# A change to a kernel

A Trainium2 kernel in raw Bass. Each change is traced through the code before it is run; then its result is given, and at the end why.

## The inputs

From the reference program:

~~~python
kernel_name = 'mk_decoder_preln_d2_seqx_r8_96b17c'
~~~

The reference program's inputs, by name, type and shape:

~~~text
x: float32 [4, 512, 128]
ctx_1024: float32 [4, 32, 128]
mask_1xSxS2_ff0: float32 [1, 512, 32]
mask_BxS2_bf0: bool [4, 32]
L0_attn_W_in: float32 [128, 4096]
L0_attn_b_in: float32 [4096]
L0_attn_W_out: float32 [1024, 128]
L0_attn_b_out: float32 [128]
L0_xattn_kernel_q: float32 [1, 1, 128, 128]
L0_xattn_kernel_k: float32 [1, 1, 128, 128]
L0_xattn_kernel_v: float32 [1, 1, 128, 128]
L0_xattn_bias_q: float32 [128]
L0_xattn_bias_k: float32 [128]
L0_xattn_bias_v: float32 [128]
L0_ffn_q_w: float32 [128, 128]
L0_ffn_q_b: float32 [128]
L0_ffn_k_w: float32 [128, 64]
L0_ffn_k_b: float32 [64]
L0_ffn_v_w: float32 [128, 64]
L0_ffn_v_b: float32 [64]
L0_ffn_o_w: float32 [128, 128]
L0_ffn_o_b: float32 [128]
L0_ffn_router_w: float32 [128, 8]
L0_ffn_router_b: float32 [8]
L0_ffn_w1: float32 [8, 128, 256]
L0_ffn_b1: float32 [8, 256]
L0_ffn_w2: float32 [8, 256, 128]
L0_ffn_b2: float32 [8, 128]
L1_attn_wq: float32 [128, 1024]
L1_attn_wk: float32 [128, 1024]
L1_attn_wv: float32 [128, 1024]
L1_attn_wo: float32 [1024, 128]
L1_attn_q_norm_w: float32 [1024]
L1_attn_k_norm_w: float32 [1024]
L1_xattn_Wq: float32 [128, 128]
L1_xattn_bq: float32 [128]
L1_xattn_Wkv: float32 [128, 256]
L1_xattn_bkv: float32 [256]
L1_xattn_Wout: float32 [128, 128]
L1_xattn_bout: float32 [128]
L1_ffn_w_gate: float32 [352, 128]
L1_ffn_w_up: float32 [352, 128]
L1_ffn_w_down: float32 [128, 352]
~~~

## The kernel

This version passes the check below. Parts that the changes do not touch are left out, as marked.

~~~python
from contextlib import ExitStack
import numpy as np
import concourse.bass as bass
from concourse import mybir
P = 128
B = 4
S = 512
QT = S // P
CK = 32
BANK = 512
BANKS = 8
H0, E0 = 16, 64
# ... lines 13 to 15 left out
HC, KPH, HDC = 16, 4, 8
GROUPS = HC // 4
# ... lines 18 to 27 left out
FI = 352
FCH = [(0, 128), (128, 128), (256, 96)]
BLK = 16
# ... lines 31 to 65 left out
def window_bias():
    slopes = (2.0 ** (-8.0 / HD1)) ** np.arange(HD1)
    out = np.zeros((3, P, HD1, P), np.float32)
    for kind, off in enumerate((0, 16, 80)):
# ... lines 70 to 97 left out
def out_key(v):
    return ("out0b", B - 1) if v >= EARLY else ("out0", v // PAIRS)
# ... lines 100 to 111 left out
def weighted_values_job(u, pool):
    return [(("PV", u), 1, [("h_done", u + 1)], pool)]
# ... lines 114 to 117 left out
def psum_jobs():
    jobs = []
    for b in range(B):
        jobs += ln_job(0, b, "A")
    jobs += [(("tb", 0), 1, [("bias_cols", 1)], "A")]
    def project_pair(u):
        return [(("K", u), 1, [("k_sb", u + 1), ("ksq", u + 1)], "A"), (("Q", u), 1, [("mq_scaled", u + 1), ("qsq", u + 1)], "A")]
    def project_values_and_gates(u):
        return [(("V", u), 1, [("v_sb", u + 1)], "A"), (("G", u), 1, [("g_sb", u + 1)], "A")]
    def query_norms(u):
        return [(("q2", u), 1, [("q2_sb", u + 1)], "A")]
    def key_norms(u):
        return [(("k2", u), 1, [("k2_sb", u + 1)], "A")]
    def scores(u, half):
        return [(("S", u, c), 1, [("guarded", 8 * u + c + 1)], "A") for c in range(4 * half, 4 * half + 4)]
    jobs += project_pair(0) + project_values_and_gates(0) + query_norms(0) + key_norms(0)
    for u in range(UNITS):
# ... lines 135 to 142 left out
        if u >= 1:
            jobs += weighted_values_job(u - 1, "PV" if u + 1 < UNITS else "cV4")
            jobs += row_sums_job(u - 1, "A" if u + 1 < UNITS else "cP")
        if after_batch(u, 3) is not None:
            jobs += ln_job(1, after_batch(u, 3), "A")
        if after_batch(u, 5) is not None:
            jobs += cross_queries_job(after_batch(u, 5), "A")
        if after_batch(u, 7) is not None:
            jobs += cross_scores_job(after_batch(u, 7), "A")
        if after_batch(u, 10) is not None:
            jobs += cross_out_job(after_batch(u, 10), "A")
        if after_batch(u, 13) is not None:
            jobs += ln_job(2, after_batch(u, 13), "A")
        if u == 4:
            jobs += [(("tb", 1), 1, [("bias_cols", 2)], "A"), (("xmask", 0), 1, [("mask_sb", 1)], "A"),
                     (("ctxT", 0), 1, [("ctxT_sb", 1)], "A")]
        if u == 6:
            jobs += [(("xk", 0), 1, [("xk_sb", 1)], "A"), (("xv", 0), 1, [("xv_sum", 1)], "A")]
        if u == 28:
            jobs += [(("tb", 2), 1, [("expand_cols", 1)], "A")]
        if u in (29, 30):
            jobs += [(("cQK", u - 29), 2, [("c_v32", 2 * (u - 29) + 2)], "A")]
        if u + 2 < UNITS:
            jobs += query_norms(u + 2) + key_norms(u + 2)
        if u >= 2 and (u - 2) % PAIRS == 0:
            b = (u - 2) // PAIRS
            jobs += [(("out0", b), 1, [("x_new", stream_no(0, b))] if b < B - 1 else [("x_part", 1)], "out0")]
# ... lines 170 to 183 left out
def stage_c_jobs():
    jobs = []
    def values_of(b):
        return [(("cV", b), 1, [("c_v", b + 1)], "cS")]
    def prepare(w):
        return (values_of(w // GROUPS) if w % GROUPS == 0 else []) + [(("cQK", w), 2, [("c_v32", 2 * w + 2)], "cP")]
    def maxima(n, j):
        return [(("cS", n, j), 1, [("c_max", 2 * n + j + 1)], "cS")]
    for n in range(CSTEPS + 20):
        if n < CSTEPS:
            jobs += maxima(n, 0)
        if 0 <= n - CLAG < CSTEPS:
            jobs += [(("cP", n - CLAG), 2, [("c_exp", n - CLAG + 1)], "cP")]
# ... lines 197 to 200 left out
        if at_window(n, 9) is not None:
            w = at_window(n, 9)
            folded = [("fold_bias", w - 3)] if w in BIAS_WINDOWS else [("folded_up", w - 7)] if w in UP_WINDOWS else []
            jobs += [(("cM", w), 1, [("c_qm", w + 1)] + folded, "cS")]
        if at_window(n, 14) is not None:
            jobs += [(("cV4", at_window(n, 14)), 1, [("c_aos", at_window(n, 14) + 1)], "cV4")]
        if at_window(n, 23) is not None:
            jobs += [(("cA", at_window(n, 23)), 1, [("c_ao", at_window(n, 23) + 1)], "cS")]
        if at_batch(n, 25) is not None:
            jobs += [(("cT", at_batch(n, 25)), 1, [("c_aot", at_batch(n, 25) + 1)], "cP")]
        if n == FOLD["turn"]:
            jobs += [(("foT", 0), 1, [("fold_turned", 1)], "cS")]
        if n == FOLD["router"]:
            jobs += [(("for", 0), 1, [("fold_router", 2)], "cS")]
        if at_batch(n, 27) is not None:
            jobs += [(("rt", at_batch(n, 27)), 1, [("r_logits", at_batch(n, 27) + 1)], "cS")]
        if n == TAIL["scores2"]:
            jobs += cross_scores_job(2, "cP")
        if n == TAIL["values0"]:
            jobs += values_of(0)
        if n == TAIL["sums31"]:
            jobs += weighted_values_job(UNITS - 1, "cV4") + row_sums_job(UNITS - 1, "cP")
        if n == TAIL["out2"]:
            jobs += cross_out_job(2, "cS")
        if n == TAIL["pieces"]:
            jobs += [(out_key(EARLY), 1, [("x_new", stream_no(0, 3))], "cS")]
        if n == TAIL["turn22"]:
            jobs += ln_job(2, 2, "cP")
        if n == TAIL["turn13"]:
            jobs += ln_job(1, 3, "cP")
        if n == TAIL["queries3"]:
            jobs += cross_queries_job(3, "cP")
        if n == TAIL["scores3"]:
            jobs += cross_scores_job(3, "cP")
        if n == TAIL["out3"]:
            jobs += cross_out_job(3, "cS")
        if n == TAIL["turn23"]:
            jobs += ln_job(2, 3, "cP")
# ... lines 239 to 243 left out
    for i in range(B * NE):
# ... lines 245 to 254 left out
        if b and e == 5:
            jobs += norm_jobs(b - 1, "all")
# ... lines 257 to 263 left out
def stage_d_jobs():
    jobs = [(("yt", 0, m), 1, [("xqk", m + 1)], "D") for m in range(2)]
    steps = B * len(TILES1)
    def start(n):
        b, ti = divmod(n, len(TILES1))
        out = []
        if ti == 0:
            for h in range(HD1):
                out += [(("dM", b, h), 1, [(("d_q", "d_k")[h % 2], HD1 // 2 * b + h // 2 + 1)], "D")]
            if b + 1 < B:
                out += [(("yt", b + 1, m), 1, [("xqk", 2 * (b + 1) + m + 1)], "D") for m in range(2)]
        return out + [(("dS", n), 2, [("d_biased", n + 1)], "D"), (("dV", n), 2, [("d_v", n + 1)], "D")]
    def finish(n):
        b, ti = divmod(n, len(TILES1))
        return [(("dO", b), 1, [("d_ot", b + 1)], "DO")] if ti == 0 else []
    def turn_out(b):
        return [(("out1", b), 1, [("x_new", 3 * B + b + 1)], "D")]
    jobs += start(0) + ln_job(3, B - 1, "D") + norm_jobs(B - 1, "D") + start(1)
    for n in range(steps):
        if n + 2 < steps:
# ... lines 284 to 288 left out
        if n >= 9 and (n - 4) % len(TILES1) == 0:
            jobs += ln_job(4, n // len(TILES1) - 1, "D")
        jobs += [(("dT", n), 2, [("d_pt", n + 1)], "D")]
    return jobs + finish(steps - 1) + turn_out(B - 1)
def stage_e_jobs():
    jobs = [(("eK", 0), 1, [("e_k", 1)])]
    jobs += [(("eV", b), 1, [("e_v4", b + 1)]) for b in range(B)]
    jobs += [(("ln", 4, B - 1), 1, [("xt_ready", 5 * B)])]
    jobs += [(("eQ", b), 1, [("e_q", b + 1)]) for b in range(B)]
    steps = B * QT
    def scores(n):
        return [(("eS", n), 1, [("e_biased", n + 1)])]
    def values(b):
        return [(("eO", b), 1, [("e_o", b + 1)])]
    def project_out(b):
        return [(("eX", b), 1, [("x_new", 4 * B + b + 1)])]
    def turn_quantized(b):
        return [(("fX", b), 1, [("f_x", b + 1)])]
    for n in range(4):
        jobs += scores(n)
    for n in range(steps):
        b, t = divmod(n, QT)
        if n + 4 < steps:
            jobs += scores(n + 4)
        jobs += [(("eT", n), 1, [("e_pt", n + 1)])]
        if t == 0 and b:
            jobs += values(b - 1)
        if t == 1 and b:
            jobs += project_out(b - 1)
        if t == 0 and b >= 2:
# ... lines 319 to 338 stand in the diff
    for key, size, read, *pool in jobs:
        name = pool[0] if pool else "all"
        at[name] += -at[name] % size
        k = POOLS[name][at[name] % len(POOLS[name])]
        waits = {}
        for j in range(k, k + size):
            for sem_name, value in user[j]:
                waits[sem_name] = max(waits.get(sem_name, 0), value)
            user[j] = read
        fulls[k] += 1
        placed[key] = (k, size, fulls[k], waits)
        at[name] += size
    return placed
def decoder_kernel(nc, a, out):
    places, n_consts = constant_places()
    placed = place_jobs(psum_jobs())
    with ExitStack() as ctx:
        def sb(name, shape, dt=F32):
            return ctx.enter_context(nc.sbuf_tensor(name, shape, dt))
        sems = {}
        def sem(name):
            if name not in sems:
                sems[name] = ctx.enter_context(nc.semaphore(name))
            return sems[name]
        PS = ctx.enter_context(nc.psum_tensor("PS", [P, BANKS, BANK], F32))
        full_sem = [ctx.enter_context(nc.semaphore(f"bank_full{k}")) for k in range(BANKS)]
        def bank(key):
            k, size = placed[key][:2]
            return PS[:, k, :] if size == 1 else PS[:, k:k + size, :]
        def full(eng, key):
            k, _, value, _ = placed[key]
            eng.wait_ge(full_sem[k], value)
# ... lines 371 to 374 left out
        ident = const("ident")
        identb = sb("identb", [P, P], BF16)
        X = sb("X", [P, B, QT, P])
# ... lines 378 to 392 left out
        for name, rows in (("L0_xattn_bias_q", 1), ("L0_xattn_bias_k", 1), ("L0_ffn_o_b", 1),
# ... lines 394 to 396 left out
            n += rows
# ... lines 398 to 417 left out
        QKROW = sb("QKROW", [1, 2 * GROUPS, P])
# ... lines 419 to 431 left out
        D, at = carve(0, [2, QT, 2, S])
# ... lines 433 to 473 left out
        for name, n in (("gate", 3 * P), ("up", 3 * P), ("down", FI)):
# ... lines 475 to 494 left out
        for shape in ([4, 32], [FI], [FI], [FI]):
# ... lines 496 to 521 left out
        WGU = flat_kvg[:, 2304:2304 + 2 * FI].rearrange("p (i n) -> p i n", i=2)
        WD = Wout[:, 0:3, :]
# ... lines 524 to 560 left out
        X_SCRATCH = []
        for at2 in (scores_at, at):
            scratch = []
            for shape in ([4, 2 * FI // BLK], [2 * FI], [2 * FI], [2 * FI]):
                t, at2 = carve(at2, shape)
                scratch.append(t)
            X_SCRATCH.append(scratch)
# ... lines 568 to 570 left out
        SG, at = carve(at, [2, 2, FI])
        HF, at = carve(at, [2, FI])
        HQ, at = carve(at, [2, 2, FI])
        HQT, at = carve(at, [2, 2, 3 * P])
        for name in ("d_weights_in", "bias_in", "e_weights_in", "gram_turned", "gram", "zy", "ss", "r_log",
                     "r_rms", "ym", "xqk", "d_q", "d_k", "d_biased", "d_v", "d_max", "d_exp", "d_norm", "d_pt",
                     "d_ot", "d_summed", "folded_weights", "folded_values", "folded_scores", "e_k", "e_v4", "e_vx", "e_kx", "e_ctx4", "e_q", "e_biased", "e_shift", "e_max",
                     "f_rounded", "f_added", "e_exp", "e_rc", "e_p", "e_pt", "e_o", "xb4", "mask_bias",
                     "f_weights_in", "f_wq", "f_w", "f_yq", "f_x", "f_silu", "f_h", "f_hq", "f_ht", "x_final"):
# ... lines 580 to 598 left out
        def turn_biases(pe, begin, done):
            pe.wait_ge(sem("expand_rows_in"), 16 * 48)
            o = begin(("tb", 2))
            for i in range(2 * GROUPS):
                mm = pe.transpose(o[:, i:i + 1], QKROW[:, i, :], ident[0:1, 0:1])
# ... lines 604 to 819 left out
        def scalar_c(act, rstd, xt_out, tail):
            def out_copy(w):
# ... lines 822 to 826 left out
                act.copy(AOS[:, w % 2], bank(("cV4", w))).then_inc(sem("c_aos"), 1)
            for n in range(CSTEPS + 21):
                m = n - CLAG
                if 0 <= m < CSTEPS:
# ... lines 831 to 833 left out
                    act.activation(PT[m % PT_SLOTS], bank(("cP", m)), ACT.Exp, scale=0.5).then_inc(sem("c_exp"), 1)
                if at_batch(n, 26) is not None:
                    b = at_batch(n, 26)
                    full(act, ("cT", b))
                    act.copy(XT[:, b], bank(("cT", b))).then_inc(sem("c_aot"), 1)
# ... lines 839 to 850 left out
            for m in range(2):
                full(act, ("gg", m))
                act.copy(GM[:, m, :], bank(("gg", m))[:, 0:P]).then_inc(sem("gram"), 1)
            for half in range(2):
                full(act, ("gn", half))
                act.copy(NVO1[:, 512 * half:512 * half + 512], bank(("gn", half))).then_inc(sem("folded_values"), 1)
            for b in range(B):
                full(act, ("rc", b))
                act.copy(CT[0:NE, b], bank(("rc", b))[0:NE, :]).then_inc(sem("r_ct"), 1)
            act.wait_ge(sem("fold_bias"), 4)
            for i in range(B * NE):
# ... lines 862 to 866 left out
                if i == 1:
                    for half in range(2):
                        full(act, ("gm", half))
                        act.copy(MQK1[:, 512 * half:512 * half + 512], bank(("gm", half))).then_inc(sem("folded_scores"), 1)
# ... lines 871 to 878 left out
            for i in range(2):
                full(act, ("fW", i))
                act.copy(WGU[:, i, :], bank(("fW", i))[:, 0:FI]).then_inc(sem("f_w"), 1)
            full(act, ("fW", 2))
            act.copy(WD[:, 0:2, :].rearrange("p c d -> p (c d)"), bank(("fW", 2))[:, 0:2 * P])
            act.copy(WD[0:96, 2, :], bank(("fW", 2))[0:96, 2 * P:3 * P]).then_inc(sem("f_w"), 1)
        def expand_weights(dve, link):
# ... lines 886 to 889 left out
            for side, src in enumerate((QW.rearrange("p (h c) -> p h c", c=HDC)[:, :, 0:KPH],
                                        KW.rearrange("p (h c) -> p h c", c=KPH))):
                dst = WX[:, side].rearrange("p g (j r) -> p (g j) r", r=32)[:, :, 0:6 * KPH]
                dve.tensor_copy(dst.rearrange("p h (t c) -> p h t c", c=KPH),
                                src.unsqueeze(2).to_broadcast([P, HC, 6, KPH])).then_inc(sem("expanded"), 1)
        def vector_c(dve, link, stats, normalize, tail):
# ... lines 896 to 912 left out
                dve.tensor_reduce(NMX[:, w % 2, t, h:h + 1], bank(("cS", n, j)), AX.X, ALU.max,
                                  negate=True).then_inc(sem("c_max"), 1)
            def split_maxima(w):
# ... lines 916 to 920 left out
                dve.tensor_tensor(part[2], RMX, part[1], ALU.subtract).then_inc(sem("c_tmx"), 1)
# ... lines 922 to 947 left out
            def router_logits(b):
                full(dve, ("rt", b))
                dve.wait_ge(sem("fold_router"), 1)
                dve.tensor_tensor(LOGITS[:, b * QT:(b + 1) * QT, :],
                                  bank(("rt", b))[:, 0:QT * NE].rearrange("p (n e) -> p n e", e=NE),
                                  RBF.unsqueeze(1).to_broadcast([P, QT, NE]), ALU.add).then_inc(sem("r_logits"), 1)
            for n in range(CSTEPS + 21):
# ... lines 955 to 959 left out
                if n == FOLD["turn"]:
                    dve.wait_ge(sem("x_new"), stream_no(0, B - 1))
                    c = NCOL["L0_ffn_o_b"]
                    dve.tensor_scalar(OBB, const("ones"), BN[:, c:c + 1], None, ALU.mult).then_inc(sem("fold_ones"), 1)
# ... lines 964 to 986 left out
            dve.tensor_tensor(LG, LOGITS, bc(TOKEN["max"]), ALU.subtract).then_inc(sem("r_shift"), 1)
# ... lines 988 to 1006 left out
            dve.tensor_tensor(CMB, WG, bc(TOKEN["weight_inv"]), ALU.mult).then_inc(sem("r_comb"), 1)
# ... lines 1008 to 1017 left out
            for i in range(B * NE):
# ... lines 1019 to 1038 left out
                dve.tensor_tensor(TMP[:, i % 2].rearrange("p (t d) -> p t d", t=QT),
                                  bank(("h2", i)).rearrange("p (t d) -> p t d", t=QT),
                                  CMB[:, b * QT:(b + 1) * QT, e].unsqueeze(2).to_broadcast([P, QT, P]),
                                  ALU.mult).then_inc(sem("weighed"), 1)
                if e == NE - 1:
                    dve.wait_ge(sem("summed"), i + 1)
                    dve.wait_ge(sem("xy"), b + 1)
                    dve.scalar_tensor_tensor(out=X[:, b], in0=ACC[:, b % 2].rearrange("p (t d) -> p t d", t=QT),
                                             scalar=0.3, in1=X[:, b], op0=ALU.mult, op1=ALU.add).then_inc(sem("x_new"), 1)
        def stack(pool, w):
# ... lines 1049 to 1053 left out
            pool.tensor_tensor(R1, V32, HI, ALU.subtract).then_inc(sem("c_rest"), 1)
# ... lines 1055 to 1061 left out
            pool.tensor_tensor(STK[:, w % 4], R1, MID, ALU.subtract).then_inc(sem("c_stack"), 1)
            if w + 1 < WINS:
                pool.wait_ge(sem("c_stack"), w + 1)
        def pool_c(pool):
            for w in range(2, WINS):
                stack(pool, w)
                if 4 <= w < 4 + B:
                    b = w - 4
                    pool.wait_ge(sem("ln_y"), norm_no(2, b))
                    pool.tensor_tensor(X[:, b], X[:, b], Y[:, b], ALU.add).then_inc(sem("xy"), 1)
# ... lines 1072 to 1172 left out
        def scalar_d(act, rstd, xt_out):
            act.preload_act_table_set("natural_log_exp_and_others")
            rstd(3, B - 1)
            def turn_y(b):
                for m in range(2):
                    full(act, ("yt", b, m))
                    act.copy(XQK[:, b % 2, m], bank(("yt", b, m))).then_inc(sem("xqk"), 1)
            def start(n):
                b, ti = divmod(n, len(TILES1))
                if ti == 0:
                    for h in range(1, HD1, 2):
                        full(act, ("dM", b, h))
                        act.copy(QT1[:, h], bank(("dM", b, h))).then_inc(sem("d_k"), 1)
# ... lines 1186 to 1198 left out
            def sum_out(b):
# ... lines 1200 to 1202 left out
                act.copy(OT1, bank(("dO", b))).then_inc(sem("d_ot"), 1)
# ... lines 1204 to 1224 left out
        def squared_norms(dve, b):
            for m in range(2):
# ... lines 1227 to 1229 left out
                dve.tensor_tensor(ZY[:, m], Y[:, b], bank(("z", b, m)).rearrange("p (t d) -> p t d", t=QT),
                                  ALU.mult).then_inc(sem("zy"), 1)
            dve.wait_ge(sem("zy"), 2 * b + 2)
            dve.tensor_reduce(SS[:, b], ZY, AX.X, ALU.add).then_inc(sem("ss"), 1)
        def vector_d(dve, link, stats, normalize, add_to_stream):
# ... lines 1235 to 1241 left out
            def scale_y(b):
                dve.wait_ge(sem("r_rms"), b + 1)
                for m in range(2):
                    if b:
                        full(dve, ("yt", b - 1, m))
                    dve.tensor_tensor(YM[:, m], Y[:, b], RMS[:, b, m].unsqueeze(2).to_broadcast([P, QT, P]),
                                      ALU.mult).then_inc(sem("ym"), 1)
            def start(n):
# ... lines 1250 to 1262 left out
                dve.scalar_tensor_tensor(out=SM[0:nq, n % 3].rearrange("p h c -> p (h c)"),
                                         in0=bank(("dS", n))[0:nq].rearrange("p k c -> p (k c)"), scalar=SCALE1,
                                         in1=BM[0:nq, kind].rearrange("p h c -> p (h c)"),
                                         op0=ALU.mult, op1=ALU.add).then_inc(sem("d_biased"), 1)
                dve.wait_ge(sem("d_biased"), n + 1)
                dve.tensor_reduce(NM1[0:nq, n % 3], SM[0:nq, n % 3], AX.X, ALU.max, negate=True).then_inc(sem("d_max"), 1)
# ... lines 1269 to 1272 left out
            def weights(n):
# ... lines 1274 to 1276 left out
                dve.tensor_tensor(SM[0:nq, n % 3], SM[0:nq, n % 3],
                                  RC1[0:nq, n % 3].unsqueeze(2).to_broadcast([nq, HD1, P]), ALU.mult).then_inc(sem("d_norm"), 1)
# ... lines 1279 to 1295 left out
        def tensor_e(pe, begin, done, ln_turn):
# ... lines 1297 to 1308 left out
            def turn_quantized(b):
                pe.wait_ge(sem("f_yq"), b + 1)
                o = begin(("fX", b))
                for t in range(QT):
                    mm = pe.transpose(o[:, t * P:(t + 1) * P], YQ[:, b % 2, t, :], ident)
                done(mm, ("fX", b))
# ... lines 1315 to 1336 left out
            for n in range(STEPS):
# ... lines 1338 to 1343 left out
                for g in range(4):
                    mm = pe.transpose(o[:, g * P:(g + 1) * P], p[:, g * P:(g + 1) * P], ident)
# ... lines 1346 to 1353 left out
            gate_and_up(pe, begin, done, 0)
# ... lines 1355 to 1357 left out
        def scalar_e(act, rstd, xt_out):
# ... lines 1359 to 1369 left out
            def turned(n):
                b, t = divmod(n, QT)
                full(act, ("eT", n))
                act.copy(PTE[:, b % 2, :, t * P:(t + 1) * P], bank(("eT", n)).rearrange("p (g q) -> p g q", g=4)
                         ).then_inc(sem("e_pt"), 1)
            def out_copy(b):
                full(act, ("eO", b))
                act.copy(OTE[:, b % 2], bank(("eO", b))).then_inc(sem("e_o"), 1)
            for n in range(STEPS + 3):
# ... lines 1379 to 1392 left out
                if t == 3 and b >= 2:
                    quantized_out(act, b - 2)
            out_copy(B - 1)
            quantized_out(act, B - 2)
        def quantized_out(act, b):
            full(act, ("fX", b))
            act.copy(XQT[:, b], bank(("fX", b))).then_inc(sem("f_x"), 1)
        def vector_e(dve, link, stats, normalize, add_to_stream):
            stats(4, B - 1)
            link(dve.tensor_copy(MB[:].rearrange("p b j -> p (b j)"), MK8[:]))
            dve.tensor_scalar(MB[:], MB[:], -3e38, 10.0, ALU.mult, ALU.mult).then_inc(sem("mask_bias"), 1)
            dve.tensor_copy(CT4.rearrange("p b (r j) -> p b r j", r=4),
                            CTXT[:].rearrange("p (b j) -> p b j", b=B).unsqueeze(2).to_broadcast([P, B, 4, CK])
# ... lines 1406 to 1408 left out
            for b in range(B):
                dve.tensor_tensor(KX[:, b], KTX[:, b].unsqueeze(1).to_broadcast([P, HX, CK]),
                                  const("xhead").unsqueeze(2).to_broadcast([P, HX, CK]), ALU.mult).then_inc(sem("e_kx"), 1)
# ... lines 1412 to 1414 left out
            def values(b):
                dve.wait_ge(sem("e_v4"), b + 1)
                dve.tensor_tensor(VX[:, b], V4[:, b].unsqueeze(1).to_broadcast([P, 4, P]),
                                  const("vhead").rearrange("p (g c) -> p g c", g=4), ALU.mult).then_inc(sem("e_vx"), 1)
            dve.wait_ge(sem("mask_bias"), 1)
            def shift(n):
# ... lines 1421 to 1426 left out
                dve.scalar_tensor_tensor(out=SE[:, n % 3], in0=bank(("eS", n)).rearrange("p (h j) -> p h j", h=HX),
                                         scalar=SCALEX, in1=MB[:, b].unsqueeze(1).to_broadcast([P, HX, CK]),
                                         op0=ALU.mult, op1=ALU.add).then_inc(sem("e_biased"), 1)
                dve.wait_ge(sem("e_biased"), n + 1)
                dve.tensor_reduce(NME[:, n % 2], SE[:, n % 3], AX.X, ALU.max).then_inc(sem("e_max"), 1)
            def sums(n):
# ... lines 1433 to 1435 left out
                link(dve.tensor_reduce(SUE[:, n % 3], PE1[:, n % 5], AX.X, ALU.add))
# ... lines 1437 to 1454 left out
            hidden(dve, link, 0, None)
# ... lines 1456 to 1458 left out
        def quantize_y(dve, link, b, last=0):
            dve.wait_ge(sem("ln_y"), norm_no(5, b))
            if b:
                dve.wait_ge(sem("f_yq"), b)
            if b >= 2:
                full(dve, ("fX", b - 2))
            quantize(dve, link, X_SCRATCH[1], P, Y[:, b].rearrange("p t d -> p (t d)"), S, YQ[:, b % 2].rearrange("p t d -> p (t d)"), "f_yq", last)
        def pool_e(pool):
            pool.wait_ge(sem("e_weights_in"), 16 * 6)
            def add_bias(b):
                pool.wait_ge(sem("ln_y"), norm_no(4, b))
                pool.tensor_tensor(X[:, b], X[:, b], EW["bias_out"].unsqueeze(1).to_broadcast([P, QT, P]),
                                   ALU.add).then_inc(sem("xb4"), 1)
            for b in range(B - 1):
                add_bias(b)
            def normalized(n):
                pool.wait_ge(sem("e_rc"), n + 1)
                pool.tensor_tensor(PE1[:, n % 5], PE1[:, n % 5], RCE[:, n % 3].unsqueeze(2).to_broadcast([P, HX, CK]),
                                   ALU.mult).then_inc(sem("e_p"), 1)
            for n in range(STEPS + 2):
                if n < STEPS:
                    pool.wait_ge(sem("e_max"), n + 1)
                    pool.tensor_tensor(SE[:, n % 3], SE[:, n % 3], NME[:, n % 2].unsqueeze(2).to_broadcast([P, HX, CK]),
                                       ALU.subtract).then_inc(sem("e_shift"), 1)
                if n >= 2:
# ... lines 1484 to 1490 stand in the diff
                pool.wait_ge(sem("f_rounded"), n + 1)
                if n >= 2:
                    full(pool, ("fT", n - 2))
                scales = scratch[0][:, 1, 0:2 * FI // BLK].unsqueeze(2).to_broadcast([P, 2 * FI // BLK, BLK])
# ... lines 1495 to 1501 stand in the diff
            by = lambda t: t[r, 0:n].rearrange("p (k i) -> p k i", i=BLK)
            wide = lambda t: t.unsqueeze(2).to_broadcast([rows, blocks, BLK])
            v = src.rearrange("p (k i) -> p k i", i=BLK)
            A, M, T = (t[r, 0:n] for t in scratch[1:4])
            link(dve.tensor_reduce(amax, v, AX.X, ALU.max, apply_absolute_value=True))
            if last:
                dve.wait_ge(sem("f_hq"), last)
            link(dve.tensor_scalar(sc, amax, float(np.float32(1 / 6)), 1e-12, ALU.mult, ALU.max))
# ... lines 1510 to 1515 stand in the diff
            if dst is None:
                added.then_inc(sem(name), 1)
                return
            link(added)
            link(dve.tensor_tensor(T, T, M, ALU.subtract))
            dve.tensor_tensor(dst.rearrange("p (k i) -> p k i", i=BLK), by(scratch[3]), wide(sc), ALU.mult
                              ).then_inc(sem(name), 1)
        STEPSF = B * QT // 2
        def gate_and_up(pe, begin, done, n):
            b, t = divmod(2 * n, QT)
            pe.wait_ge(sem("f_x"), b + 1)
            for i, key in enumerate(("fG", "fU")):
                o = begin((key, n))
# ... lines 1529 to 1608 stand in the diff
                if b == 1:
                    sp.dma_start(C[:], a["consts"]).then_inc(sem("consts_in"), 16)
                sp.dma_start(X[:, b], a["x"][b].rearrange("(t p) d -> p t d", p=P)).then_inc(sem(f"x_in{b}"), 16)
            b_in = a["L0_attn_b_in"].rearrange("(r e) -> r e", e=E0)
            for half in range(2):
                sp.dma_start(BROW[:, half * 64:half * 64 + 64], b_in).then_inc(sem("rows_in"), 16)
            w_in = a["L0_attn_W_in"].rearrange("d (h k e) -> d k h e", k=4, e=E0)
            for heads, name in ((slice(0, 2), "win_first_in"), (slice(2, H0), "win_in")):
                if name == "win_in":
                    sp.dma_start(BV[:], a["L0_attn_b_in"].rearrange("(h k e) -> h k e", k=4, e=E0)[:, 2, :]
                                 .partition_broadcast(P)).then_inc(sem("bv_in"), 16)
                sp.dma_start(WQ[:, 0, heads], w_in[:, 0, heads]).then_inc(sem(name), 16)
                for kind in range(3):
                    sp.dma_start(WKVG[:, kind, heads], w_in[:, kind + 1, heads]).then_inc(sem(name), 16)
            sp.dma_start(Bout[:], a["L0_attn_b_out"].partition_broadcast(P)).then_inc(sem("bcast_in"), 16)
            sp.dma_start(Wout[:], a["L0_attn_W_out"].rearrange("(c p) d -> p c d", p=P)).then_inc(sem("bcast_in"), 16)
            for name in NCOL:
                src = a[name]
                src = src.rearrange("e (c f) -> (e c) f", f=P) if name == "L0_ffn_b1" else src.rearrange("(r f) -> r f", f=P)
                sp.dma_start(NROW[NCOL[name]:NCOL[name] + src.shape[0], :], src).then_inc(sem("cols_in"), 16)
            for i, name in enumerate(("kernel_q", "kernel_k", "kernel_v")):
                sp.dma_start(XK[:, i, :], a["L0_xattn_" + name][0, 0]).then_inc(sem("xw_in"), 16)
            sp.dma_start(BXV[:], a["L0_xattn_bias_v"].partition_broadcast(P)).then_inc(sem("xw_in"), 16)
            sp.dma_start(CTX[:], a["ctx_1024"].rearrange("b s d -> (b s) d")).then_inc(sem("xw_in"), 16)
            for b in range(B):
                sp.dma_start(MSK[:, :, b * CK:(b + 1) * CK],
                             a["mask_1xSxS2_ff0"][0].rearrange("(t p) s -> p t s", p=P)).then_inc(sem("xw_in"), 16)
            for t, src in ((QW, a["L0_ffn_q_w"]), (KW, a["L0_ffn_k_w"]), (VW, a["L0_ffn_v_w"]), (OW, a["L0_ffn_o_w"]),
# ... lines 1637 to 1640 left out
                sp.dma_start(t[:], src).then_inc(sem("cw_in"), 16)
            sp.wait_ge(sem("row_set"), 2)
            for t in range(6):
                for side, src in enumerate((a["L0_ffn_q_b"].rearrange("(o g j c) -> o g j c", o=1, g=GROUPS, j=4)[:, :, :, 0:KPH],
                                            a["L0_ffn_k_b"].rearrange("(o g j c) -> o g j c", o=1, g=GROUPS, j=4))):
                    for g in range(GROUPS):
                        dst = QKROW[:, side * GROUPS + g, :].rearrange("o (j r) -> o j r", j=4)[:, :, t * KPH:(t + 1) * KPH]
                        sp.dma_start(dst, src[:, g]).then_inc(sem("expand_rows_in"), 16)
            sp.wait_ge(sem("g_sb"), UNITS)
            sp.wait_ge(sem("q_stack"), UNITS)
            for t, src in ((WQK1[0], a["L1_attn_wq"]), (WQK1[1], a["L1_attn_wk"]), (WV1, a["L1_attn_wv"]),
                           (WO1, a["L1_attn_wo"].rearrange("(h p) d -> p h d", p=P))):
                sp.dma_start(t, src).then_inc(sem("d_weights_in"), 16)
            sp.dma_start(MK8[:], a["mask_BxS2_bf0"].rearrange("b s -> (b s)").partition_broadcast(P)
                         ).then_inc(sem("d_weights_in"), 16)
            sp.wait_ge(sem("x_new"), stream_no(0, B - 1))
            for name in ("gate", "up"):
                w = a["L1_ffn_w_" + name]
                for c, (r0, n) in enumerate(FCH):
                    sp.dma_start(FW[name][0:n, c * P:(c + 1) * P], w[r0:r0 + n, :]).then_inc(sem("f_weights_in"), 16)
            sp.dma_start(FW["down"], a["L1_ffn_w_down"]).then_inc(sem("f_weights_in"), 16)
            sp.wait_ge(sem("weighed"), B * NE)
            sp.wait_ge(sem("x_new"), 3 * B)
            sp.dma_start(BM, a["window_bias"].rearrange("p (k h c) -> p k h c", k=3, h=HD1)
                         ).then_inc(sem("bias_in"), 16)
            wkv = a["L1_xattn_Wkv"]
            for name, src in (("q", a["L1_xattn_Wq"]), ("k", wkv[:, 0:P]), ("v", wkv[:, P:2 * P]),
                              ("out", a["L1_xattn_Wout"]), ("bias_v", a["L1_xattn_bkv"][P:2 * P].partition_broadcast(P)),
# ... lines 1669 to 1675 stand in the diff
        def _(pe):
            order = iter(placed)
            def begin(key):
                assert next(order) == key, key
                for name, value in placed[key][3].items():
                    pe.wait_ge(sem(name), value)
                return bank(key)
            def done(mm, key):
                mm.then_inc(full_sem[placed[key][0]], 1)
            def transposes(key, src):
                o = begin(key)
                for t in range(QT):
                    mm = pe.transpose(o[:, t * P:(t + 1) * P], src[:, t, :], ident)
                done(mm, key)
            def ln_turn(k, b):
                pe.wait_ge(sem("ln_y"), norm_no(k, b))
                transposes(("ln", k, b), Y[:, b])
            def wpair(p, kind):
                return WKVG[:, kind, 2 * p:2 * p + 2, :].rearrange("p h e -> p (h e)")
            def project_pair(u):
                b, p = divmod(u, PAIRS)
                o = begin(("K", u))
                done(pe.matmul(o, wpair(p, 0), XT[:, b], start=True, stop=True), ("K", u))
# ... lines 1699 to 1736 left out
            def weighted_values(u):
                pe.wait_ge(sem("v_sb"), u + 1)
                o = begin(("PV", u))
                for kt in range(QT):
                    if kt % 2 == 0:
                        pe.wait_ge(sem("w_ready"), 2 * u + kt // 2 + 1)
                    for hd in range(2):
                        mm = pe.matmul(o[hd * 64:hd * 64 + 64, :], VA[:, u % 3, kt, hd * 64:hd * 64 + 64],
                                       D[:, u % 2, kt, hd, :], start=kt == 0, stop=kt == QT - 1)
                done(mm, ("PV", u))
# ... lines 1747 to 1784 left out
            def turn_constants():
                pe.wait_ge(sem("cols_in"), 16 * len(NCOL))
                o = begin(("tb", 1))
                done(pe.transpose(o[:, 0:N_COLS], NROW[0:N_COLS, :], ident[0:N_COLS, 0:N_COLS]), ("tb", 1))
# ... lines 1789 to 1791 left out
                done(pe.transpose(o[:, 0:P], CTX[:], ident), ("ctxT", 0))
# ... lines 1793 to 1803 left out
            done(pe.transpose(o[:, 0:64], BROW[:], ident[0:64, 0:64]), ("tb", 0))
# ... lines 1805 to 1881 left out
        def _(act):
# ... lines 1883 to 1887 left out
            def xt_out(k, b):
                full(act, ("ln", k, b))
                act.copy(XT[:, b], bank(("ln", k, b))).then_inc(sem("xt_ready"), 1)
            def chunk(u, half):
                return D[:, u % 2, 2 * half:2 * half + 2].rearrange("p k h q -> p (k h q)")
# ... lines 1893 to 1895 left out
            def weights(u):
# ... lines 1897 to 1902 left out
                between(u)
# ... lines 1904 to 1913 left out
            def between(u):
                if after_batch(u, 1) is not None:
                    rstd(1, after_batch(u, 1))
                if after_batch(u, 3) is not None:
                    xt_out(1, after_batch(u, 3))
                if after_batch(u, 5) is not None:
                    cross_queries_out(after_batch(u, 5))
                if after_batch(u, 7) is not None:
                    cross_scores_out(after_batch(u, 7))
                if after_batch(u, 11) is not None:
                    rstd(2, after_batch(u, 11))
                if after_batch(u, 13) is not None:
                    xt_out(2, after_batch(u, 13))
                if u == 4:
                    full(act, ("xmask", 0))
                    act.copy(MT, bank(("xmask", 0))).then_inc(sem("mask_sb"), 1)
                    full(act, ("ctxT", 0))
                    act.copy(CTXT[:], bank(("ctxT", 0))[:, 0:P]).then_inc(sem("ctxT_sb"), 1)
                if u == 6:
                    full(act, ("xk", 0))
                    act.wait_ge(sem("bias_cols"), 2)
                    c = NCOL["L0_xattn_bias_k"]
                    act.activation(xkT, bank(("xk", 0))[:, 0:P], ACT.Relu, bias=BN[:, c:c + 1]).then_inc(sem("xk_sb"), 1)
                if u in (29, 30):
                    heads_out(act, u - 29)
# ... lines 1939 to 1981 left out
        def _(dve):
            steps = [0]
            def link(ins):
                steps[0] += 1
                ins.then_inc(sem("dve_chain"), 1)
                dve.wait_ge(sem("dve_chain"), steps[0])
# ... lines 1988 to 2011 left out
            def evacuate_pair(u):
# ... lines 2013 to 2020 left out
                dve.scalar_tensor_tensor(out=KSQ, in0=bank(("K", u)), scalar=BKP[:, p:p + 1], in1=SK[:, u % 2, :],
                                         op0=ALU.add, op1=ALU.mult).then_inc(sem("ksq"), 1)
                dve.wait_ge(sem("mq_scaled"), u + 1)
                dve.scalar_tensor_tensor(out=QSQ, in0=bank(("Q", u)), scalar=BQP[:, p:p + 1], in1=MQ[:, u % 2, :],
                                         op0=ALU.add, op1=ALU.mult).then_inc(sem("qsq"), 1)
            def evacuate_values(u):
                p = u % PAIRS
                full(dve, ("V", u))
                dve.tensor_tensor(VA[:, u % 3], bank(("V", u)).rearrange("p (k e) -> p k e", k=QT),
                                  BV[:, 2 * p:2 * p + 2, :].rearrange("p h e -> p (h e)").unsqueeze(1)
                                  .to_broadcast([P, QT, P]), ALU.add).then_inc(sem("v_sb"), 1)
            def query_norms(u):
# ... lines 2033 to 2035 left out
                dve.tensor_scalar(QX, bank(("q2", u)), -0.5, None, ALU.mult).then_inc(sem("q2_sb"), 1)
# ... lines 2037 to 2055 left out
                dve.tensor_scalar(D[:, u % 2, kt, hd, :], bank(("S", u, c)), K2[:, u % 2, kt, hd:hd + 1], 1e-30,
                                  ALU.add, ALU.max).then_inc(sem("guarded"), 1)
            def gated(u):
# ... lines 2059 to 2065 left out
                dve.tensor_tensor(HT[:, u % 3, :], bank(("PV", u)), GR, ALU.mult).then_inc(sem("h_done"), 1)
# ... lines 2067 to 2083 left out
            dve.tensor_copy(identb[:], ident).then_inc(sem("identb_ready"), 1)
# ... lines 2085 to 2094 left out
            dve.tensor_scalar(PIECES[:], const("ones"), const("is_piece"), None, ALU.mult).then_inc(sem("pieces_set"), 1)
# ... lines 2096 to 2174 left out
        def _(pool):
# ... lines 2176 to 2179 left out
            def sum_weights(u):
# ... lines 2181 to 2183 left out
                pool.tensor_tensor(WSUM[:, u % 2], D[:, u % 2, 0], D[:, u % 2, 1], ALU.add).then_inc(sem("w_paired"), 1)
# ... lines 2185 to 2187 left out
                pool.tensor_tensor(WPAIR, D[:, u % 2, 2], D[:, u % 2, 3], ALU.add).then_inc(sem("w_paired"), 1)
                pool.wait_ge(sem("w_paired"), 2 * u + 2)
                pool.tensor_tensor(WSUM[:, u % 2], WSUM[:, u % 2], WPAIR, ALU.add).then_inc(sem("w_summed"), 1)
            def split_norms(u):
# ... lines 2192 to 2194 left out
                pool.tensor_scalar(HIQ, QX, const("piece_drops_high"), 0.0, ALU.mult, ALU.add).then_inc(sem("q_high"), 1)
# ... lines 2196 to 2198 left out
                pool.tensor_tensor(R1Q, QX, HIQ, ALU.subtract).then_inc(sem("q_rest"), 1)
                pool.wait_ge(sem("q_rest"), u + 1)
                pool.tensor_scalar(MIDQ, R1Q, const("piece_drops_mid"), 0.0, ALU.mult, ALU.add).then_inc(sem("q_mid"), 1)
# ... lines 2202 to 2204 left out
                pool.tensor_tensor(STKQ[:, u % 2], R1Q, MIDQ, ALU.subtract).then_inc(sem("q_stack"), 1)
            def scale_gates(u):
# ... lines 2207 to 2210 left out
                pool.tensor_tensor(GR, GA[:, u % 3, :], RR, ALU.mult).then_inc(sem("gr"), 1)
# ... lines 2212 to 2252 left out
~~~

## The check

Each version is built for the chip and then run in the instruction-level simulator with its race detector on. The run must end, and the outputs must be finite and agree with the reference within bounds. A version can fail by a data race, a semaphore race, a deadlock, NaN or inf, wrong values, a read of memory that it has not written, or a refusal by the build. The simulator fills memory that was never written with NaN and refuses most reads of bytes that still belong to an earlier tile.

## Change 1, to the kernel above

~~~diff
--- before.py
+++ after.py
@@ -319,20 +319,22 @@
             jobs += turn_quantized(b - 2)
     return jobs + gate_and_up_jobs(0) + values(B - 1) + project_out(B - 1) + turn_quantized(B - 2)
 def gate_and_up_jobs(n):
-    return [(("fG", n), 2, [("f_silu", n + 1)]), (("fU", n), 2, [("f_h", n + 1)])]
+    return [(("fG", n), 2, [("f_silu", n + 1)], "fG"), (("fU", n), 2, [("f_h", n + 1)], "fU")]
 def stage_f_jobs():
-    jobs = []
-    steps = B * QT // 2
-    for n in range(steps):
-        if n == 4:
-            jobs += [(("fX", B - 1), 1, [("f_x", B)])]
-        if n + 1 < steps:
-            jobs += gate_and_up_jobs(n + 1)
-        if n:
-            jobs += [(("fD", n - 1), 1, [("x_final", n)])]
-        jobs += [(("fT", n), 2, [("f_ht", n + 1)])]
-    return jobs + [(("fD", steps - 1), 1, [("x_final", steps)])]
-POOLS = {"all": range(BANKS), "D": range(0, 6), "DO": range(6, 8), "A": range(0, 6), "PV": range(6, 7), "out0": range(7, 8), "cS": range(0, 3), "cV4": range(3, 4), "cP": range(4, 8)}
+    jobs = gate_and_up_jobs(1)
+    last = B * QT // 2 - 1
+    for n in range(last + 1):
+        if n == QUANTIZED_AT:
+            jobs += [(("fX", B - 1), 1, [("f_x", B)], "fG")]
+        if n + 2 <= last:
+            jobs += gate_and_up_jobs(n + 2)
+        if n < last:
+            jobs += [(("fT", n), 2, [("f_ht", n + 1), ("x_final", n + 1)], "fT")]
+        else:
+            jobs += [(("fL", j), 1, [("f_ht", last + 1 + j)], "fG") for j in range(2)]
+    return jobs
+QUANTIZED_AT = 4
+POOLS = {"fG": range(2, 4), "fU": range(4, 8), "fT": range(0, 2), "all": range(BANKS), "D": range(0, 6), "DO": range(6, 8), "A": range(0, 6), "PV": range(6, 7), "out0": range(7, 8), "cS": range(0, 3), "cV4": range(3, 4), "cP": range(4, 8)}
 def place_jobs(jobs):
     at = {name: 0 for name in POOLS}
     fulls, user, placed = [0] * BANKS, [[]] * BANKS, {}
@@ -1484,7 +1486,7 @@
                     normalized(n - 2)
                 if n == 6:
                     add_bias(B - 1)
-            for n in range(STEPSF):
+            for n in range(STEPSF - 1):
                 scratch = X_SCRATCH[n % 2]
                 pool.wait_ge(sem("f_added"), n + 1)
                 pool.tensor_tensor(scratch[3], scratch[3], scratch[2], ALU.subtract).then_inc(sem("f_rounded"), 1)
@@ -1495,7 +1497,7 @@
                 by = lambda t: t.rearrange("p (k i) -> p k i", i=BLK)
                 pool.tensor_tensor(by(HQ[:, n % 2].rearrange("p t n -> p (t n)")), by(scratch[3]), scales, ALU.mult
                                    ).then_inc(sem("f_hq"), 1)
-        def quantize(dve, link, scratch, rows, src, n, dst, name, last=0):
+        def quantize(dve, link, scratch, rows, src, n, dst, name, last=0, between=None):
             blocks = n // BLK
             r = slice(0, rows)
             amax, sc, rc = (scratch[0][r, k, 0:blocks] for k in range(3))
@@ -1510,6 +1512,8 @@
             link(dve.reciprocal(rc, sc))
             link(dve.scalar_tensor_tensor(out=by(scratch[1]), in0=v, scalar=1.0 - 2.0 ** -24, in1=wide(rc),
                                           op0=ALU.mult, op1=ALU.mult))
+            if between:
+                between()
             link(dve.tensor_scalar(M.bitcast(U32), A.bitcast(U32), 0x7F800000, None, ALU.bitwise_and))
             link(dve.tensor_scalar(M, M, 1.0, 3.0 * 2.0 ** 21, ALU.max, ALU.mult))
             added = dve.tensor_tensor(T, A, M, ALU.add)
@@ -1529,80 +1533,113 @@
                 for j in range(2):
                     mm = pe.matmul(o[:, j, 0:FI], XQT[:, b, (t + j) * P:(t + j + 1) * P], WGU[:, i, :], start=True, stop=True)
                 done(mm, (key, n))
+        def sum_of(n, j):
+            return (bank(("fT", n))[:, j] if n < STEPSF - 1 else bank(("fL", j)))[:, 3 * P:4 * P]
         def tensor_f(pe, begin, done):
-            def down(n):
-                pe.wait_ge(sem("f_ht"), n + 1)
-                o = begin(("fD", n))
-                for j in range(2):
+            last = STEPSF - 1
+            def down(n, halves=(0, 1)):
+                for j in halves:
+                    pe.wait_ge(sem("f_ht"), n + 1 + (j if n == last else 0))
                     for c, (r0, k) in enumerate(FCH):
-                        mm = pe.matmul(o[:, j * P:(j + 1) * P], HQT[0:k, n % 2, j, c * P:(c + 1) * P], WD[0:k, c, :],
+                        mm = pe.matmul(sum_of(n, j), HQT[0:k, n % 2, j, c * P:(c + 1) * P], WD[0:k, c, :],
                                        start=c == 0, stop=c == 2)
-                done(mm, ("fD", n))
+                    if n == last or j == 1:
+                        mm.then_inc(sem("f_d"), 1)
+            def turn_half(o, n, j):
+                for c, (r0, k) in enumerate(FCH):
+                    mm = pe.transpose(o[0:k, c * P:(c + 1) * P], HQ[:, n % 2, j, r0:r0 + k], ident)
+                return mm
+            gate_and_up(pe, begin, done, 1)
             for n in range(STEPSF):
-                if n == 4:
+                if n == QUANTIZED_AT:
                     pe.wait_ge(sem("f_yq"), B)
                     o = begin(("fX", B - 1))
                     for t in range(QT):
                         mm = pe.transpose(o[:, t * P:(t + 1) * P], YQ[:, (B - 1) % 2, t, :], ident)
                     done(mm, ("fX", B - 1))
-                if n + 1 < STEPSF:
-                    gate_and_up(pe, begin, done, n + 1)
                 if n:
                     down(n - 1)
-                pe.wait_ge(sem("f_hq"), n + 1)
-                o = begin(("fT", n))
-                for j in range(2):
-                    for c, (r0, k) in enumerate(FCH):
-                        mm = pe.transpose(o[0:k, j, c * P:(c + 1) * P], HQ[:, n % 2, j, r0:r0 + k], ident)
-                done(mm, ("fT", n))
-            down(STEPSF - 1)
+                if n + 2 < STEPSF:
+                    gate_and_up(pe, begin, done, n + 2)
+                if n < last:
+                    pe.wait_ge(sem("f_hq"), n + 1)
+                    o = begin(("fT", n))
+                    for j in range(2):
+                        mm = turn_half(o[:, j, :], n, j)
+                    done(mm, ("fT", n))
+                else:
+                    for j in range(2):
+                        pe.wait_ge(sem("f_hq"), n + 1 + j)
+                        done(turn_half(begin(("fL", j)), n, j), ("fL", j))
+            for j in range(2):
+                down(last, (j,))
         def silu(act, n):
             full(act, ("fG", n))
             if n >= 2:
                 act.wait_ge(sem("f_h"), n - 1)
             act.activation(SG[:, n % 2], bank(("fG", n))[:, :, 0:FI], ACT.Silu).then_inc(sem("f_silu"), 1)
         def scalar_f(act, rstd):
+            last = STEPSF - 1
             def turned(n):
                 full(act, ("fT", n))
                 if n >= 2:
-                    full(act, ("fD", n - 2))
+                    act.wait_ge(sem("f_d"), n - 1)
                 act.copy(HQT[:, n % 2, :, 0:2 * P], bank(("fT", n))[:, :, 0:2 * P])
                 act.copy(HQT[0:96, n % 2, :, 2 * P:3 * P], bank(("fT", n))[0:96, :, 2 * P:3 * P]).then_inc(sem("f_ht"), 1)
-            for n in range(STEPSF):
-                if n == 4:
-                    quantized_out(act, B - 1)
+            for n in range(last):
                 if n + 1 < STEPSF:
                     silu(act, n + 1)
+                if n == QUANTIZED_AT:
+                    quantized_out(act, B - 1)
                 if n == 0:
                     act.preload_act_table_set("natural_log_exp_and_others")
                     rstd(5, B - 1)
                 turned(n)
+            act.wait_ge(sem("f_d"), last - 1)
+            for j in range(2):
+                full(act, ("fL", j))
+                act.copy(HQT[:, last % 2, j, 0:2 * P], bank(("fL", j))[:, 0:2 * P])
+                act.copy(HQT[0:96, last % 2, j, 2 * P:3 * P], bank(("fL", j))[0:96, 2 * P:3 * P]).then_inc(sem("f_ht"), 1)
         def hidden(dve, link, n, add):
             dve.wait_ge(sem("f_silu"), n + 1)
             full(dve, ("fU", n))
             if n:
                 dve.wait_ge(sem("f_added"), n)
             dve.tensor_tensor(HF, SG[:, n % 2], bank(("fU", n))[:, :, 0:FI], ALU.mult).then_inc(sem("f_h"), 1)
-            if n >= 2:
-                add(n - 2)
             dve.wait_ge(sem("f_h"), n + 1)
             quantize(dve, link, X_SCRATCH[n % 2], P, HF.rearrange("p t n -> p (t n)"), 2 * FI, None, "f_added",
-                     max(n - 1, 0))
+                     max(n - 1, 0), add if n >= 2 else None)
         def vector_f(dve, link, normalize):
+            last = STEPSF - 1
             def add(n):
                 b, t = divmod(2 * n, QT)
-                full(dve, ("fD", n))
-                dve.tensor_tensor(X[:, b, t:t + 2], X[:, b, t:t + 2], bank(("fD", n))[:, 0:2 * P].rearrange("p (t d) -> p t d", t=2),
-                                  ALU.add).then_inc(sem("x_final"), 1)
-            for n in range(STEPSF):
-                if n:
-                    hidden(dve, link, n, add)
+                dve.wait_ge(sem("f_d"), n + 1)
+                dve.tensor_tensor(X[:, b, t:t + 2], X[:, b, t:t + 2], bank(("fT", n))[:, :, 3 * P:4 * P], ALU.add).then_inc(sem("x_final"), 1)
+            for n in range(1, STEPSF):
+                hidden(dve, link, n, lambda: add(n - 2))
                 if n == 1:
                     normalize(5, B - 1)
                 if n == 2:
                     quantize_y(dve, link, B - 1, n)
-            add(STEPSF - 2)
-            add(STEPSF - 1)
+            scratch = X_SCRATCH[last % 2]
+            by = lambda t, j: t[:, j * FI:(j + 1) * FI].rearrange("p (k i) -> p k i", i=BLK)
+            blocks = FI // BLK
+            dve.wait_ge(sem("f_added"), last + 1)
+            link(dve.tensor_tensor(scratch[3], scratch[3], scratch[2], ALU.subtract))
+            full(dve, ("fT", last - 2))
+            hq = HQ[:, last % 2].rearrange("p t n -> p (t n)")
+            for j in range(2):
+                scales = scratch[0][:, 1, j * blocks:(j + 1) * blocks].unsqueeze(2).to_broadcast([P, blocks, BLK])
+                if j:
+                    dve.wait_ge(sem("f_hq"), last + 1)
+                else:
+                    dve.wait_ge(sem("f_hq"), last)
+                dve.tensor_tensor(by(hq, j), by(scratch[3], j), scales, ALU.mult).then_inc(sem("f_hq"), 1)
+            add(last - 1)
+            b, t = divmod(2 * last, QT)
+            for j in range(2):
+                dve.wait_ge(sem("f_d"), last + 1 + j)
+                dve.tensor_tensor(X[:, b, t + j], X[:, b, t + j], sum_of(last, j), ALU.add).then_inc(sem("x_final"), 1)
         @block.sync
         def _(sp):
             for b in range(B):
@@ -1669,7 +1706,7 @@
                               ("bias_out", a["L1_xattn_bout"].partition_broadcast(P))):
                 sp.dma_start(EW[name], src).then_inc(sem("e_weights_in"), 16)
             for b in range(B):
-                sp.wait_ge(sem("x_final"), QT // 2 * (b + 1))
+                sp.wait_ge(sem("x_final"), QT // 2 * (b + 1) + (1 if b == B - 1 else 0))
                 sp.dma_start(out[b].rearrange("(t p) d -> p t d", p=P), X[:, b]).then_inc(sem("out_done"), 16)
             sp.wait_ge(sem("out_done"), 16 * B)
         @block.tensor
~~~

### Trace

1. Hunks in order.
 - `gate_and_up_jobs`: `fG` moves to pool "fG" (banks 2-3), `fU` to pool "fU" (banks 4-7).
 - `stage_f_jobs`: gate/up runs two steps ahead, `fD` jobs vanish, `fT` uses banks 0-1, `fX` 3 and the new `fL` 0/1 use pool "fG".
 - Pool engine loop: 7 trips instead of 8.
 - `quantize`: `between` callback after the scaling.
 - `tensor_f`: down-projection sums go to columns 384:512 of the turned banks; new semaphore `f_d`; last step split in halves.
 - `scalar_f`: `turned` waits `f_d`; `quantized_out` follows `silu`; last step in halves.
 - `hidden`/`vector_f`: `add` moves into `between`; DVE does the last rounding and scaling of `HQ`.
 - Sync: last `x_final` wait becomes 9.

2. Job order against PE order. STEPSF = 8, last = 7. Jobs: gu1; gu2, fT0; gu3, fT1; gu4, fT2; gu5, fT3; fX3, gu6, fT4; gu7, fT5; fT6; fL0, fL1. `tensor_f` begins gu1, then per n: fX at 4, gu(n+2) while n+2 < 8, fT(n) or fL. `down` calls no `begin`. The `assert next(order) == key` holds.

3. Placement. Each `fG` starts at an even count, bank 2. After fG0..fG5 the count is 12, so fX3 takes bank 2 and the count becomes 13; fG6 rounds to 14, bank 2 again, waiting `f_x` 4 (bank 2) and `f_silu` 6 (bank 3). fG7 leaves 18, so fL0 is bank 2 and fL1 bank 3, both waiting `f_silu` 8. fU alternates 4-5 and 6-7, so fU(n+2) waits `f_h` n+1. Full counts are kept on the first bank, and `full` reads the same count.

4. Does fX3 deadlock? It waits `f_silu` 6, given by `silu(5)`. ACT at n=4 runs `silu(n + 1)` before `quantized_out(act, B - 1)`. fG5 was issued at PE trip 3. `f_yq` 4 comes from DVE after `hidden(2)`, whose callback needs `f_d` 1 (PE trip 1). Closed. gu6 then waits `f_x` 4, given by that same `quantized_out`.

5. First trips. PE: gu1 (`f_x` 1), gu2 waits `f_silu` 2 and `f_h` 1; ACT trip 0 gives `silu(1)`. fT0 waits `f_hq` 1 from Pool. Trip 1: down(0) waits `f_ht` 1, gives `f_d` 1; gu3 waits `f_silu` 3, `f_h` 2; fT1 waits `f_ht` 1 and `x_final` 1. The latter is `add(0)` inside `hidden(2)`, which needs `f_silu` 3 (ACT trip 1, after `turned(0)`), fU2 (already issued), `f_added` 2 and `f_hq` 1. All precede fT1.

6. Middle and last waits. fT(n) needs `x_final` n from `add(n-1)` in `hidden(n+1)`; fU(n+1) was issued at PE trip n-1 and down(n-1) precedes fT(n). fT6 needs `x_final` 6, from `hidden(7)`; `silu(7)` is at ACT trip 6, before `turned(6)`. No cycle. The lambda's `n` is used while that loop value is current.

7. Could the shared turned/sum bank collide? ACT reads fT(n) columns 0:384; `down` waits for `f_ht` n+1, attached to the later copy. The Trainium skill's PSUM page says engines must stay apart by bank and quadrant, not by address, and that ScalarE is strict FIFO. PE therefore writes 384:512 only after ACT's copies. DVE reads after `f_d` n+1; PE's next write to banks 0-1 is fT(n+1), held by `x_final` n+1. Closed.

8. Accumulation. A start matmul clears the bits of the whole 2 KiB bank, not the data, by the PSUM page. The three chunks for one j run consecutively in one bank, and j=0 and j=1 have different banks. The turned data is already in `HQT`. Sums are sound. The columns are 384 + 128 = 512, exactly a bank.

9. `f_d` counts. One increment for each n below 7, on the j=1, c=2 matmul; that matmul follows j=0, and the tensor page states that matmuls complete in order. Values 1..7, then 8 and 9. `turned(n)` waits n-1, freeing `HQT` after down(n-2). The last copies wait 6, down(5), which used slot 1. DVE waits 8 and 9. Closed. `f_d` is not in the printed name list, but `sem(name)` creates it on first use.

10. DVE's last quantization. `f_added` 8 precedes the linked subtraction on `X_SCRATCH[1]`. Scratch row 1 holds 44 scales; 22 per half. `full(dve, ("fT", last - 2))` is fT5, the last reader of `HQ` slot 1. Can Pool's and DVE's `f_hq` increments mix? DVE waits 7, all of Pool's, before its own 8, and waits 8 before 9. PE waits 8 and 9. Closed. Pool touches this scratch last at n=5, and `hidden(7)` waits `f_hq` 6.

11. Last halves. fL0 is in bank 2, fL1 in bank 3. `f_ht` runs to 7 by `turned(0..6)`, then 8 and 9; down waits 8 and 9. ACT reading bank 3 overlaps PE in bank 2 only. DVE reads bank 2 after `f_d` 8 while PE works in bank 3. No collision.

12. `between` and stream. It runs after a linked write of A and before M is formed; `add` touches `X` and PSUM only. `x_final`: 6 in hidden(2..7), 7, then 8 and 9. Batch 2 leaves at 6, batch 3 at 9. Shapes [128,2,128] match. `quantize_y(3)` keeps its `f_hq` 2 wait for scratch 1.

13. Stage E tail. gu0 is now on banks 2-5, but eO3, eX3 and fX2 still take the next "all" banks. If one lands on 2-5, PE waits `f_silu` 1 or `f_h` 1. Would ACT's `silu(0)` then sit behind `out_copy(B - 1)`? The place of `silu(0)` and the stage C jobs that set the "all" count are left out. Three consecutive places would avoid 2-5 if they start at 6 or 7. The choice of 0-1 for `fT` and 2-7 for the others is compatible with that, but proves nothing. This stays the one open risk.

14. Forecast. Nothing printed fails. The riskiest new access is the sum written beside turned data in banks 0-1, closed by the `f_ht` wait before it and `("x_final", n + 1)` after it. The residual danger is a deadlock in the stage E tail, resting on omitted lines. The version should pass.

Verdict before the run: it passes the check (chance of passing: 79 in 100).

### Result

The version passed the check. It also gave the right result on a Trainium2 chip.

## Why change 1 passed

A near version failed with a data race:

~~~text
PsumBankConflict: PSUM bank conflict (core 0): DVE READ(PS) and the earlier PE WRITE(PS) both use PSUM bank 4, partitions 0-31, and nothing orders them: the earlier instruction is PE instruction #3699 and engine DVE is only synchronized with PE instructions through #3692.
Prior Instruction I-6095 :  PE Matmult out=[dt.float32@PS_set+2400:[[4096, 128], [1, 128]]] in=[dt.float32@Wout_set+256:[[1024, 96], [1, 128]], dt.float32@ARENA_set+25776:[[31412, 96], [1, 128]]] start_tensor_calc=False stop_tensor_calc=True tile_size=(128, 128) tile_position=(0, 0) 
[cut]
~~~

From that version to this one (the hunks that bear on the fault; 3 others are left out):

~~~diff
--- before.py
+++ after.py
@@ -330,7 +330,7 @@
             jobs += gate_and_up_jobs(n + 2)
         if n < last:
-            jobs += [(("fT", n), 2, [("f_ht", n + 1)], "fT")]
+            jobs += [(("fT", n), 2, [("f_ht", n + 1), ("x_final", n + 1)], "fT")]
         else:
-            jobs += [(("fL", j), 1, [("f_ht", last + 1 + j)], "fT") for j in range(2)]
+            jobs += [(("fL", j), 1, [("f_ht", last + 1 + j)], "fG") for j in range(2)]
     return jobs
 QUANTIZED_AT = 4
@@ -1534,15 +1534,13 @@
                     mm = pe.matmul(o[:, j, 0:FI], XQT[:, b, (t + j) * P:(t + j + 1) * P], WGU[:, i, :], start=True, stop=True)
                 done(mm, (key, n))
-        def sum_of(n):
-            return bank(("fU", n))[:, :, FI:FI + P]
+        def sum_of(n, j):
+            return (bank(("fT", n))[:, j] if n < STEPSF - 1 else bank(("fL", j)))[:, 3 * P:4 * P]
         def tensor_f(pe, begin, done):
             last = STEPSF - 1
             def down(n, halves=(0, 1)):
-                if n >= 2:
-                    pe.wait_ge(sem("x_final"), n - 1)
                 for j in halves:
                     pe.wait_ge(sem("f_ht"), n + 1 + (j if n == last else 0))
                     for c, (r0, k) in enumerate(FCH):
-                        mm = pe.matmul(sum_of(n)[:, j, :], HQT[0:k, n % 2, j, c * P:(c + 1) * P], WD[0:k, c, :],
+                        mm = pe.matmul(sum_of(n, j), HQT[0:k, n % 2, j, c * P:(c + 1) * P], WD[0:k, c, :],
                                        start=c == 0, stop=c == 2)
                     if n == last or j == 1:
@@ -1617,5 +1615,5 @@
                 b, t = divmod(2 * n, QT)
                 dve.wait_ge(sem("f_d"), n + 1)
-                dve.tensor_tensor(X[:, b, t:t + 2], X[:, b, t:t + 2], sum_of(n), ALU.add).then_inc(sem("x_final"), 1)
+                dve.tensor_tensor(X[:, b, t:t + 2], X[:, b, t:t + 2], bank(("fT", n))[:, :, 3 * P:4 * P], ALU.add).then_inc(sem("x_final"), 1)
             for n in range(1, STEPSF):
                 hidden(dve, link, n, lambda: add(n - 2))
~~~

The change was most likely to break where the down-projection sums share PSUM banks with another engine's data. They now go to `[:, 3 * P:4 * P]` of the `fT` banks 0-1. For that pair of banks, `down` waits `f_ht` n+1 after ACT's copies, DVE reads after `f_d` n+1, and `("x_final", n + 1)` in the job holds back fT(n+1). The last sums, in `fL` banks 2 and 3, have the same `f_ht` and `f_d` waits.

The near version put them in `bank(("fU", n))[:, :, FI:FI + P]`. Its message gives a PE write at PS+2400 = 4·512 + 352, which is the j=0 sum in bank 4. Gate/up runs two steps ahead and `fU` alternates over two bank pairs, so sum n-1 lies in the banks of fU(n+1). DVE's read there is most likely the one in `hidden(n + 1)`, which waits for fU(n+1) and `f_silu` but not for `down(n-1)`. The columns differ, but the bank does not. `x_final` n-1, waited for in the old `down`, orders only an older add and what DVE did before it, not DVE's later read.

The deciding rule is in the Trainium skill's PSUM page: engines must be kept apart by bank and quadrant, whatever the address. The message applies the same rule.

The trace in hindsight. Step 7 decided it, with steps 3 and 6: it tested the shared bank by bank rather than by column, and closed both sides with `f_ht` n+1 and `x_final` n+1. Recounted: fG7 ends the pool at 18, so fL0 and fL1 take banks 2 and 3; `f_d` and `x_final` both end at 9; 44 scales split into 22 and 22. Step 13 rested on left-out lines, the place of `silu(0)` and the "all" count. The pass settles that no deadlock arises there, though not which banks eO3, eX3 and fX2 take.

To carry over. When matmul sums move into spare columns of a PSUM bank pair that a pipeline reuses, list every engine's access to those banks over all iterations in flight. Check that a wait orders each pair of accesses by different engines to one bank and quadrant, even where the columns are disjoint.
